# A change to a kernel

A Trainium2 kernel in Tile for eight cores. Each change is traced through the code before it is run; then its result is given, and at the end why.

## The inputs

From the reference program:

~~~python
kernel_name = 'mk_audio_tower_d1_tok_audfeat1024_r4_880198'
~~~

The reference program's inputs, by name, type and shape, before any split over the cores:

~~~text
x: bfloat16 [8, 750, 256]
L0_tok_conv_w: bfloat16 [256, 256, 2]
L0_tok_conv_b: bfloat16 [256]
L0_tok_ln_gamma: bfloat16 [256]
L0_tok_ln_beta: bfloat16 [256]
L0_attn_W_qkv: bfloat16 [256, 3072]
L0_attn_W_out: bfloat16 [1024, 256]
L0_ffn_router_w: bfloat16 [256, 8]
L0_ffn_router_b: bfloat16 [8]
L0_ffn_w1: bfloat16 [8, 256, 2048]
L0_ffn_b1: bfloat16 [8, 2048]
L0_ffn_w2: bfloat16 [8, 1024, 256]
L0_ffn_b2: bfloat16 [8, 256]
~~~

## The kernel

This version passes the check below.

~~~python
from contextlib import ExitStack
import concourse.bass as bass
from concourse import mybir
from concourse.libnrt import PhysicalAddress, get_dma_mask_from_physical, logical_to_physical_core_id
BF = mybir.dt.bfloat16
F32 = mybir.dt.float32
F16 = mybir.dt.float16
I32 = mybir.dt.int32
ALU = mybir.AluOpType
ACT = mybir.ActivationFunctionType
EngineType = mybir.EngineType
AX = mybir.AxisListType
P = 125
NT = 3
T = 375
NE = 8
CAP = 128
EPS = 1e-5
WORST = CAP
BASE = (0, T - 2 * CAP, T - CAP)
LAST = (NE - 3, NE - 2, NE - 1)
ROW = 512
OFF = [0, 0, 375]
def input_shard_spec():
    return {"x": (("core_a", "core_b", "hbm"), None, None)}
def kernel(tc, ins, outs):
    nc = tc.nc
    out = outs[0]
    x = ins["x"]
    with (
        tc.sbuf_pool(name="const", bufs=1) as cp,
        tc.sbuf_pool(name="work", bufs=2) as wp,
        tc.psum_pool(name="psm", bufs=4) as pm,
    ):
        es = ExitStack()
        pb = es.enter_context(tc.psum_pool(name="psb", bufs=2))
        ap_ = es.enter_context(tc.sbuf_pool(name="early", bufs=1))
        def mm_tile(shape, dtype=F32):
            return pm.tile(shape, dtype, name="mm", tag="mm")
        onesf = cp.tile([128, 128], BF, name="onesf")
        nc.vector.memset(onesf[:], 1.0)
        ident = cp.tile([128, 128], BF, name="ident")
        nc.gpsimd.affine_select(
            out=ident[:], in_=onesf[:], pattern=[[-1, 128]], compare_op=ALU.is_equal, fill=0.0, base=0,
            channel_multiplier=1,
        )
        half = cp.tile([128, 128], BF, name="half")
        nc.vector.tensor_scalar(out=half[:], in0=ident[:], scalar1=0.5, scalar2=None, op0=ALU.mult)
        neghalf = cp.tile([128, 1], F32, name="neghalf")
        nc.vector.memset(neghalf[:], -0.5)
        wsrc = cp.tile([128, 512], BF, name="wsrc")
        nc.vector.memset(wsrc[:], 0.0)
        def keep_warm(n, cols=512):
            for _ in range(n):
                w = pm.tile([128, 512], F32, name="mm", tag="mm")
                nc.tensor.matmul(w[:, 0:cols], lhsT=wsrc[:, 0:128], rhs=wsrc[:, 0:cols], start=True, stop=True)
        warm_act = cp.tile([1, 1], F32, name="warm_act")
        nc.vector.memset(warm_act[:], 0.0)
        nc.scalar.activation(out=warm_act[:], in_=warm_act[:], func=ACT.Exp)
        rows = cp.tile([128, 768], BF, name="rows")
        nc.vector.memset(rows[:], 0.0)
        xv = x[0, :, :].flatten().rearrange("(c p f) -> p c f", c=NT, p=P)
        x_sb = ap_.tile([P, NT, 512], BF, name="x_sb")
        cw_sb = ap_.tile([128, 2, 512], BF, name="cw_sb")
        nc.sync.dma_start(
            out=cw_sb[:],
            in_=ins["L0_tok_conv_w"][:, :, :].flatten().rearrange("(c p f) -> p c f", c=2, p=128),
        )
        nc.sync.dma_start(out=x_sb[:, 0, :], in_=xv[:, 0, :])
        nc.sync.dma_start(out=x_sb[:, 1:3, :], in_=xv[:, 1:3, :])
        nc.sync.dma_start(out=rows[0:1, 0:256], in_=ins["L0_tok_conv_b"][None, :])
        nc.sync.dma_start(out=rows[0:1, 256:512], in_=ins["L0_tok_ln_gamma"][None, :])
        nc.sync.dma_start(out=rows[0:1, 512:768], in_=ins["L0_tok_ln_beta"][None, :])
        wqkv = ap_.tile([128, 2, 3072], BF, name="wqkv")
        wqv = ins["L0_attn_W_qkv"].rearrange("(k p) f -> p k f", p=128)
        for s3 in (0, 1, 2):
            nc.sync.dma_start(out=wqkv[:, :, s3 * 1024:(s3 + 1) * 1024], in_=wqv[:, :, s3 * 1024:(s3 + 1) * 1024])
        rbp = cp.tile([128, 1, NE], BF, name="rbp")
        nc.gpsimd.memset(rbp[:], 0.0)
        nc.gpsimd.dma_start(out=rbp[0:1, 0, :], in_=ins["L0_ffn_router_b"][None, :])
        wout = cp.tile([128, 8, 256], BF, name="wout")
        nc.sync.dma_start(out=wout[:], in_=ins["L0_attn_W_out"].rearrange("(k p) f -> p k f", p=128))
        rw = cp.tile([128, 2, 8], BF, name="rw")
        nc.sync.dma_start(out=rw[:], in_=ins["L0_ffn_router_w"].rearrange("(k p) f -> p k f", p=128))
        b1s = cp.tile([128, 2048], BF, name="b1s")
        nc.gpsimd.memset(b1s[:], 0.0)
        nc.sync.dma_start(out=b1s[0:8, :], in_=ins["L0_ffn_b1"][:, :])
        b2s = cp.tile([8, 256], BF, name="b2s")
        nc.sync.dma_start(out=b2s[:], in_=ins["L0_ffn_b2"][:, :])
        w1 = cp.tile([128, NE, 2, 2048], BF, name="w1")
        w2 = cp.tile([128, NE, 8, 256], BF, name="w2")
        for e in range(NE):
            nc.sync.dma_start(
                out=w1[:, e, :, :], in_=ins["L0_ffn_w1"][e, :, :].rearrange("(k p) f -> p k f", p=128)
            )
            nc.sync.dma_start(
                out=w2[:, e, :, :], in_=ins["L0_ffn_w2"][e, :, :].rearrange("(k p) f -> p k f", p=128)
            )
        ut = cp.tile([128, 128], BF, name="ut")
        nc.gpsimd.affine_select(
            out=ut[:], in_=onesf[:], pattern=[[1, 128]], compare_op=ALU.is_gt, fill=0.0, base=0,
            channel_multiplier=-1,
        )
        iota = cp.tile([128, NE * CAP], F16, name="iota")
        nc.gpsimd.iota(iota[:], pattern=[[1, NE * CAP]], base=0, channel_multiplier=0,
                       allow_small_or_imprecise_dtypes=True)
        iem8 = cp.tile([128, NE], F32, name="iem8")
        nc.gpsimd.iota(iem8[:], pattern=[[1, NE]], base=-8, channel_multiplier=0,
                       allow_small_or_imprecise_dtypes=True)
        eoff = cp.tile([128, NT, NE], BF, name="eoff")
        nc.gpsimd.memset(eoff[:], 0.0)
        nc.gpsimd.iota(eoff[0:1, :, :], pattern=[[0, NT], [CAP, NE]], base=0, channel_multiplier=0,
                       allow_small_or_imprecise_dtypes=True)
        pidx = cp.tile([128, NT], F32, name="pidx")
        for j in range(NT):
            nc.gpsimd.iota(pidx[:, j:j + 1], pattern=[[0, 1]], base=BASE[j], channel_multiplier=1,
                           allow_small_or_imprecise_dtypes=True)
        ecap = cp.tile([128, NE], F32, name="ecap")
        nc.gpsimd.iota(ecap[:], pattern=[[CAP, NE]], base=0, channel_multiplier=0,
                       allow_small_or_imprecise_dtypes=True)
        ut8 = cp.tile([8, NE], F16, name="ut8")
        nc.gpsimd.tensor_copy(ut8[:], ut[0:8, 0:8])
        identh = cp.tile([128, 128], F16, name="identh")
        nc.gpsimd.tensor_copy(identh[:], ident[:])
        cwt = ap_.tile([128, 2, 2, 256], BF, name="cwt")
        xt = ap_.tile([128, NT, 4, P], BF, name="xt")
        def x_transpose(c):
            tp = mm_tile([128, 4, 128], BF)
            for q in range(4):
                nc.tensor.transpose(tp[:, q, 0:P], x_sb[:, c, q * 128:(q + 1) * 128], ident[0:P, 0:P])
            (nc.scalar.copy if c else nc.vector.tensor_copy)(xt[:, c, :, :], tp[:, :, 0:P])
        cbig = pb.tile([P, 2, 512], F32, name="cbig", tag="big")
        cbig2 = pb.tile([P, 2, 512], F32, name="cbig", tag="big")
        cps = [cbig[:, 0, 0:256], cbig2[:, 0, 0:256], mm_tile([P, 256])[:]]
        def conv(c):
            ps = cps[c]
            for k in range(2):
                for ih in range(2):
                    q = k * 2 + ih
                    nc.tensor.matmul(ps, lhsT=xt[:, c, q, :], rhs=cwt[:, k, ih, :], start=(q == 0), stop=False,
                                     skip_group_check=(q != 0))
                    nc.tensor.matmul(ps[:, ih * 128:(ih + 1) * 128], lhsT=xt[:, c, q, :], rhs=half[:],
                                     start=False, stop=False, skip_group_check=True)
            nc.tensor.matmul(ps, lhsT=onesf[:, 0:P], rhs=rows[:, 0:256], start=False, stop=True)
        with tc.manual_schedule(engines={EngineType.PE}):
            keep_warm(4)
            keep_warm(1, 256)
            cwv = cw_sb[:].rearrange("p c (i k) -> p c k i", k=2)
            for k in range(2):
                tp = mm_tile([128, 2, 256], BF)
                for ih in range(2):
                    for oc in range(2):
                        nc.tensor.transpose(
                            tp[:, ih, oc * 128:(oc + 1) * 128], cwv[:, oc, k, ih * 128:(ih + 1) * 128], ident[:]
                        )
                (nc.vector.tensor_copy if k else nc.scalar.copy)(cwt[:, k, :, :], tp[:])
            gb = cp.tile([128, 512], F32, name="gb")
            g_ps = mm_tile([128, 512])
            x_transpose(0)
            keep_warm(1, 256)
            x_transpose(1)
            conv(0)
            nc.tensor.matmul(g_ps[:], lhsT=onesf[:], rhs=rows[:, 256:768], start=True, stop=True)
            nc.scalar.copy(gb[:], g_ps[:])
            conv(1)
            x_transpose(2)
            conv(2)
            keep_warm(13)
        class LN:
            def __init__(self, src):
                self.src = src
            def stats(self):
                self.st = wp.tile([P, nc.vector.BN_STATS_DIM], F32, name="st", bufs=4)
                nc.vector.bn_stats(out=self.st[:], in_=self.src)
            def aggr(self, pool_eps=True):
                mv = wp.tile([P, nc.vector.BN_AGGR_DIM], F32, name="mv", bufs=6)
                nc.vector.bn_aggr(out=mv[:], in_=self.st[:])
                rstd = wp.tile([P, 1], F32, name="rstd", bufs=6)
                (nc.gpsimd if pool_eps else nc.vector).tensor_scalar(
                    out=rstd[:], in0=mv[:, 1:2], scalar1=EPS, scalar2=None, op0=ALU.add)
                self.pow = nc.gpsimd.tensor_tensor(out=rstd[:], in0=rstd[:], in1=neghalf[0:P, :], op=ALU.pow)
                self.mu, self.rstd = mv[:, 0:1], rstd[:]
            def apply(self, dst):
                nc.vector.tensor_scalar(out=dst, in0=self.src, scalar1=self.mu, scalar2=self.rstd,
                                        op0=ALU.subtract, op1=ALU.mult)
            def apply_act(self, dst):
                nb = wp.tile([P, 1], F32, name="nb", bufs=3)
                nc.gpsimd.tensor_scalar(out=nb[:], in0=self.mu, scalar1=self.rstd, scalar2=-1.0,
                                        op0=ALU.mult, op1=ALU.mult)
                nc.scalar.activation(out=dst, in_=self.src, func=ACT.Identity, bias=nb[:], scale=self.rstd)
        def transpose_to(dstT, src, c):
            tp = mm_tile([128, 2, 128], BF)
            for k in range(2):
                nc.tensor.transpose(tp[:, k, 0:P], src[0:P, c, k * 128:(k + 1) * 128], ident[0:P, 0:P])
            nc.scalar.copy(dstT[:, :, c * P:(c + 1) * P], tp[:, :, 0:P])
        h = cp.tile([P, NT, 256], F32, name="h")
        n1 = ap_.tile([P, NT, 256], BF, name="n1")
        nT = ap_.tile([128, 2, T], BF, name="nT")
        la = [LN(cps[c]) for c in range(NT)]
        lb = [LN(h[:, c, :]) for c in range(NT)]
        t1s = [wp.tile([P, 256], F32, name="t1", bufs=3) for c in range(NT)]
        def ln_t(c):
            nc.vector.scalar_tensor_tensor(out=t1s[c][:], in0=cps[c], scalar=la[c].mu, in1=gb[0:P, 0:256],
                                           op0=ALU.subtract, op1=ALU.mult)
        def ln_h(c):
            nc.vector.scalar_tensor_tensor(out=h[:, c, :], in0=t1s[c][:], scalar=la[c].rstd,
                                           in1=gb[0:P, 256:512], op0=ALU.mult, op1=ALU.add)
        vaug = cp.tile([P, NT, 16, 65], BF, name="vaug")
        nc.gpsimd.memset(vaug[:, :, :, 64:65], 1.0)
        qk = cp.tile([128, 2, 8, T], BF, name="qk")
        def qk_proj(hp):
            for s in range(2):
                ps = mm_tile([128, T])
                for k in range(2):
                    col = s * 1024 + hp * 128
                    nc.tensor.matmul(ps[:], lhsT=wqkv[:, k, col:col + 128], rhs=nT[:, k, :], start=(k == 0),
                                     stop=(k == 1))
                (nc.scalar.copy if s == 0 else nc.vector.tensor_copy)(qk[:, s, hp, :], ps[:])
        def v_proj(c, half_):
            ps = mm_tile([P, 512])
            for k in range(2):
                col = 2048 + half_ * 512
                nc.tensor.matmul(ps[:], lhsT=nT[:, k, c * P:(c + 1) * P], rhs=wqkv[:, k, col:col + 512],
                                 start=(k == 0), stop=(k == 1))
            (nc.scalar.copy if half_ == 0 else nc.vector.tensor_copy)(
                vaug[:, c, half_ * 8:(half_ + 1) * 8, 0:64], ps[:].rearrange("p (h d) -> p h d", d=64))
        with tc.manual_schedule(engines={EngineType.DVE, EngineType.Pool, EngineType.PE}):
            la[0].stats()
            la[0].aggr(False)
            ln_t(0)
            la[1].stats()
            la[1].aggr()
            ln_h(0)
            ln_t(1)
            lb[0].stats()
            lb[0].aggr(False)
            la[2].stats()
            la[2].aggr()
            ln_h(1)
            ln_t(2)
            lb[1].stats()
            lb[0].apply_act(n1[:, 0, :])
            transpose_to(nT, n1, 0)
            lb[1].aggr(False)
            ln_h(2)
            lb[2].stats()
            lb[2].aggr(False)
            lb[1].apply(n1[:, 1, :])
            v_proj(0, 0)
            transpose_to(nT, n1, 1)
            lb[2].apply(n1[:, 2, :])
            v_proj(0, 1)
            transpose_to(nT, n1, 2)
            v_proj(1, 0)
            qk_proj(0)
            v_proj(1, 1)
            hhi = ap_.tile([P, NT, 256], BF, name="hhi")
            hlo = ap_.tile([P, NT, 256], BF, name="hlo")
            for c in range(NT):
                nc.gpsimd.tensor_copy(hhi[:, c, :], h[:, c, :])
                nc.gpsimd.tensor_tensor(out=hlo[:, c, :], in0=h[:, c, :], in1=hhi[:, c, :], op=ALU.subtract)
        O = ap_.tile([P, NT, 1024], BF, name="O")
        OT = cp.tile([128, 8, T], BF, name="OT")
        rall = cp.tile([P, 8, 2, 3, 1], F32, name="rall")
        pts = {}
        pta = [ap_.tile([P, 2, 512], BF, name=f"pta{i}") for i in range(3)]
        ptb = [ap_.tile([P, 2, 256], BF, name=f"ptb{i}") for i in range(3)]
        for a_, b_ in zip(pta, ptb):
            nc.gpsimd.memset(a_[:, :, 500:512], 0.0)
            nc.gpsimd.memset(b_[:, :, 250:256], 0.0)
        def qk_block(dst, hp, j):
            lo = j * P
            for hh in range(2):
                b = hh * 64
                nc.tensor.matmul(dst[:, hh, :], lhsT=qk[b:b + 64, 1, hp, lo:lo + P], rhs=qk[b:b + 64, 0, hp, lo:T],
                                 start=True, stop=True)
        def mask(blk):
            nc.gpsimd.affine_select(out=blk, in_=blk, pattern=[[0, 2], [1, P]], compare_op=ALU.is_ge, fill=0.0,
                                    base=0, channel_multiplier=-1)
        def scores_02(hp):
            pt = pts[hp][0]
            sc = pb.tile([P, 2, 512], F32, name="sc", tag="big")
            qk_block(sc[:, :, 0:375], hp, 0)
            qk_block(sc[:, :, 375:500], hp, 2)
            nc.scalar.activation(out=pt[:, :, 0:500], in_=sc[:, :, 0:500], func=ACT.Exp, scale=0.125)
            mask(pt[:, :, 0:P])
            mask(pt[:, :, 375:375 + P])
        def scores_1(hp):
            pts[hp] = pta[hp % 3], ptb[hp % 3]
            pt1 = pts[hp][1]
            sc = pb.tile([P, 2, 512], F32, name="sc", tag="big")
            qk_block(sc[:, :, 0:250], hp, 1)
            nc.scalar.activation(out=pt1[:, :, 0:250], in_=sc[:, :, 0:250], func=ACT.Exp, scale=0.125)
            mask(pt1[:, :, 0:P])
        def attend(hp):
            pt, pt1 = pts.pop(hp)
            av = mm_tile([128, 2, 3, 65])
            for hh in range(2):
                for i in range(3):
                    for j in range(i + 1):
                        o = OFF[j] + (i - j) * P
                        nc.tensor.matmul(av[:, hh, i, :], lhsT=(pt1 if j == 1 else pt)[:, hh, o:o + 128], rhs=vaug[:, j, hp * 2 + hh, :],
                                         start=(j == 0), stop=(j == i))
            r = rall[:, hp, :, :, :]
            nc.vector.reciprocal(r, av[0:P, :, :, 64:65])
            nc.vector.tensor_tensor(
                out=O[:, :, hp * 128:(hp + 1) * 128].rearrange("p i (h d) -> p h i d", h=2),
                in0=av[0:P, :, :, 0:64], in1=r.to_broadcast([P, 2, 3, 64]), op=ALU.mult,
            )
        def o_transpose(hp, src, act=False):
            tp = mm_tile([128, 3, 128], BF)
            for i in range(3):
                nc.tensor.transpose(tp[:, i, 0:P], src[0:P, i, hp * 128:(hp + 1) * 128], ident[0:P, 0:P])
            (nc.scalar.copy if act else nc.vector.tensor_copy)(OT[:, hp, :].rearrange("p (i t) -> p i t", i=3), tp[:, :, 0:P])
        h2 = cp.tile([P, NT, 256], F32, name="h2")
        n2 = cp.tile([128, NT, 256], BF, name="n2")
        nc.gpsimd.memset(n2[:], 0.0)
        slot = cp.tile([128, NT, 1], F32, name="slot")
        nc.gpsimd.memset(slot[:], -1.0)
        n2T = cp.tile([128, 2, T], BF, name="n2T")
        b1T = cp.tile([128, 16, NE], F32, name="b1T")
        wps = []
        def b1_transpose():
            tp = mm_tile([128, 16, 16], BF)
            for m in range(16):
                nc.tensor.transpose(tp[:, m, 0:8], b1s[0:8, m * 128:(m + 1) * 128], ident[0:8, 0:8])
            nc.vector.tensor_copy(b1T[:], tp[:, :, 0:8])
        def out_proj(c, hps_, first=False):
            if first:
                nc.tensor.matmul(wps[c], lhsT=ident[0:P, 0:P], rhs=hhi[:, c, :], start=True, stop=False)
                nc.tensor.matmul(wps[c], lhsT=ident[0:P, 0:P], rhs=hlo[:, c, :], start=False, stop=False)
            for hp in hps_:
                nc.tensor.matmul(wps[c], lhsT=OT[:, hp, c * P:(c + 1) * P], rhs=wout[:, hp, :], start=False,
                                 stop=(hp == 7))
        with tc.manual_schedule(engines={EngineType.PE}):
            scores_1(0)
            scores_02(0)
            qk_proj(1)
            v_proj(2, 0)
            v_proj(2, 1)
            qk_proj(2)
            for hp in range(7):
                scores_1(hp + 1)
                scores_02(hp + 1)
                if hp < 5:
                    qk_proj(hp + 3)
                if hp == 6:
                    scr = cp.tile([1, 1], F32, name="scr")
                    nc.scalar.activation(out=scr[:], in_=pts[7][0][0:1, 0, 490:491], func=ACT.Sigmoid)
                attend(hp)
                if hp:
                    o_transpose(hp - 1, O)
                if hp == 5:
                    b1_transpose()
            wob = pb.tile([P, 2, 512], F32, name="wob", tag="big")
            wob2 = pb.tile([P, 2, 512], F32, name="wob", tag="big")
            wps += [wob[:, 0, 0:256], wob2[:, 0, 0:256], mm_tile([P, 256])[:]]
            out_proj(0, range(6), True)
            attend(7)
            o_transpose(6, O, True)
            out_proj(1, range(6), True)
            o_transpose(7, O)
            out_proj(0, (6,))
            out_proj(1, (6,))
            out_proj(2, (), True)
            out_proj(0, (7,))
            out_proj(1, (7,))
            out_proj(2, range(8))
            lc = [LN(wps[c]) for c in range(NT)]
            mv2 = cp.tile([P, NT, nc.vector.BN_AGGR_DIM], F32, name="mv2")
            rs2 = cp.tile([P, NT], F32, name="rs2")
            def rstd2(lo, hi):
                nc.vector.tensor_scalar(out=rs2[:, lo:hi], in0=mv2[:, lo:hi, 1], scalar1=EPS, scalar2=None, op0=ALU.add)
                return nc.gpsimd.tensor_tensor(out=rs2[:, lo:hi], in0=rs2[:, lo:hi],
                                               in1=neghalf[0:P, :].to_broadcast([P, hi - lo]), op=ALU.pow)
            with tc.manual_schedule(engines={EngineType.DVE, EngineType.Activation}):
                lc[0].stats()
                lc[1].stats()
                for c in range(NT):
                    if c == 2:
                        lc[c].stats()
                    nc.vector.bn_aggr(out=mv2[:, c, :], in_=lc[c].st[:])
                    nc.scalar.copy(h2[:, c, :], wps[c])
                    lc[c].src, lc[c].mu, lc[c].rstd = h2[:, c, :], mv2[:, c, 0:1], rs2[:, c:c + 1]
                    if c:
                        last_pow = rstd2(*((0, 2) if c == 1 else (2, 3)))
                es.close()
                lp_ = es.enter_context(tc.sbuf_pool(name="late", bufs=1, reuse_waits="tile"))
                pl = es.enter_context(tc.psum_pool(name="psl", bufs=1, reuse_waits="tile"))
                hgs = [pl.tile([128, 4, CAP], F32, name=f"hg{i}") for i in range(2)]
                has = [pl.tile([128, 4, CAP], F32, name=f"ha{i}") for i in range(2)]
                def zero_fill(t_):
                    nc.tensor.matmul(t_[:].rearrange("p a b -> p (a b)"), lhsT=wsrc[:, 0:128], rhs=wsrc[:], start=True,
                                     stop=True)
                for t_ in hgs + has + has[0:1]:
                    zero_fill(t_)
                for c in range(NT):
                    lc[c].apply(n2[0:P, c, :])
                    transpose_to(n2T, n2, c)
            lg = mm_tile([P, NT, NE])
            for c in range(NT):
                nc.tensor.matmul(lg[:, c, :], lhsT=onesf[:, 0:P], rhs=rbp[:, 0, :], start=True, stop=False)
                for k in range(2):
                    nc.tensor.matmul(lg[:, c, :], lhsT=n2T[:, k, c * P:(c + 1) * P], rhs=rw[:, k, :], start=False,
                                     stop=(k == 1))
            g2 = [mm_tile([128, 4, CAP]) for _ in range(2)]
            for t_ in g2:
                zero_fill(t_)
        okm = cp.tile([P, 48], F32, name="okm")
        rflat = rall[:].rearrange("p a b c d -> p (a b c d)")
        nc.gpsimd.tensor_scalar(out=okm[:], in0=rflat, scalar1=1e-25, scalar2=None, op0=ALU.is_ge)
        okm2 = cp.tile([P, 48], F32, name="okm2")
        nc.gpsimd.tensor_scalar(out=okm2[:], in0=rflat, scalar1=1e25, scalar2=None, op0=ALU.is_le)
        nc.gpsimd.tensor_tensor(out=okm[:], in0=okm[:], in1=okm2[:], op=ALU.mult)
        bad = cp.tile([P, 1], F32, name="bad")
        nc.vector.tensor_reduce(out=bad[:], in_=okm[:], axis=AX.X, op=ALU.min)
        badb = cp.tile([P, 1], BF, name="badb")
        nc.gpsimd.tensor_scalar(out=badb[:], in0=bad[:], scalar1=-512.0, scalar2=512.0, op0=ALU.mult, op1=ALU.add)
        oh = cp.tile([P, NT, NE], BF, name="oh")
        i8 = iem8[0:P, None, :].to_broadcast([P, NT, NE])
        def top1(lg):
            mx = wp.tile([P, NT, 1], F32, name="mx")
            nc.vector.tensor_reduce(out=mx[:], in_=lg[:], axis=AX.X, op=ALU.max)
            ge = wp.tile([P, NT, NE], F32, name="ge")
            nc.vector.tensor_tensor(out=ge[:], in0=lg[:], in1=mx[:].to_broadcast([P, NT, NE]), op=ALU.is_ge)
            nc.vector.tensor_tensor(out=ge[:], in0=ge[:], in1=i8, op=ALU.mult)
            idx = wp.tile([P, NT, 1], F32, name="idx")
            nc.vector.tensor_reduce(out=idx[:], in_=ge[:], axis=AX.X, op=ALU.min)
            nc.vector.tensor_tensor(out=oh[:], in0=i8, in1=idx[:].to_broadcast([P, NT, NE]), op=ALU.is_equal)
        mx1 = cp.tile([P, NT, 1], F32, name="mx1")
        nc.vector.tensor_reduce(out=mx1[:], in_=lg[:], axis=AX.X, op=ALU.max)
        nc.vector.tensor_tensor(out=oh[:], in0=lg[:], in1=mx1[:].to_broadcast([P, NT, NE]), op=ALU.is_ge)
        cnt = mm_tile([1, NE])
        cum = mm_tile([P, NT, NE])
        cntT = hgs[0][0:NE, 0, 0:1]
        with tc.manual_schedule(engines={EngineType.PE}):
            nc.tensor.matmul(cum[:], lhsT=onesf[:, 0:P], rhs=eoff[:], start=True, stop=False)
            nc.tensor.matmul(cnt[:], lhsT=onesf[0:P, 0:1], rhs=badb[:].to_broadcast([P, NE]), start=True, stop=False)
            for c in range(NT):
                nc.tensor.matmul(cnt[:], lhsT=onesf[0:P, 0:1], rhs=oh[:, c, :], start=False, stop=(c == 2))
            nc.tensor.matmul(cum[:, 1:3, :], lhsT=onesf[0:P, 0:P], rhs=oh[:, 0:2, :], start=False, stop=False,
                             skip_group_check=True)
            nc.tensor.matmul(cum[:, 2, :], lhsT=onesf[0:P, 0:P], rhs=oh[:, 0, :], start=False, stop=False,
                             skip_group_check=True)
            nc.tensor.matmul(cum[:], lhsT=ut[0:P, 0:P], rhs=oh[:], start=False, stop=True)
            for c in range(NT):
                nc.tensor.matmul(cntT, lhsT=oh[:, c, :], rhs=onesf[0:P, 0:1], start=(c == 0), stop=(c == 2))
            g3 = [mm_tile([128, 4, CAP]) for _ in range(2)]
            for t_ in has + g3:
                zero_fill(t_)
        worst = lp_.tile([1, 1], I32, name="worst")
        cnt_i = lp_.tile([1, NE], I32, name="cnt_i")
        cnt_f = lp_.tile([1, NE], F32, name="cnt_f")
        csum = lp_.tile([1, 2], F32, name="csum")
        nc.vector.tensor_scalar(out=cnt_i[:], in0=cnt[:], scalar1=1.0, scalar2=float(CAP), op0=ALU.max, op1=ALU.min)
        rk = cp.tile([P, NT, NE], F32, name="rk")
        nc.vector.tensor_tensor(out=rk[:], in0=cum[:], in1=oh[:], op=ALU.mult)
        nc.vector.tensor_reduce(out=slot[0:P, :, :], in_=rk[:], axis=AX.X, op=ALU.add)
        regs = [nc.tensor.alloc_register(name=f"cnt{e}") for e in range(NE)]
        one_r = nc.tensor.alloc_register(name="one")
        nc.tensor.reg_mov(one_r, 1)
        sreg = [nc.tensor.shape_register(e) for e in range(NE)]
        eng = nc.scalar
        rr = [eng.alloc_register(name=f"acnt{e}") for e in range(NE)]
        one = eng.alloc_register(name="aone")
        eng.reg_mov(one, 1)
        asr = [eng.shape_register(e) for e in range(NE)]
        for g in range(2):
            gs = slice(g * 4, g * 4 + 4)
            nc.tensor.load(regs[gs], cnt_i[0:1, gs])
            nc.tensor.move_shape(sreg[gs], [[(one_r, r), (one_r, one_r), (one_r, one_r), (one_r, one_r)]
                                            for r in regs[gs]])
            eng.load(rr[gs], cnt_i[0:1, gs])
            eng.move_shape(asr[gs], [[(one, r), (one, one), (one, one), (one, one)] for r in rr[gs]])
        perm = lp_.tile([128, NT, NE * CAP], BF, name="perm")
        xg = lp_.tile([128, 2, NE * CAP], BF, name="xg")
        pieces = ((0, 2), (2, 5), (5, 8))
        for e0, e1 in pieces:
            cs = slice(e0 * CAP, e1 * CAP)
            for c in range(NT):
                nc.vector.tensor_scalar(out=perm[:, c, cs], in0=iota[:, cs], scalar1=slot[:, c, :], scalar2=None,
                                        op0=ALU.is_equal)
        def gather(i):
            e0, e1 = pieces[i]
            for k in range(2):
                ps = ((hgs[1], has[1]), g2, g3)[i][k]
                for e in range(e0, e1):
                    for c in range(NT):
                        nc.tensor.matmul(ps[:, e - e0, :].shape_from_register(sreg[e]),
                                         lhsT=n2[:, c, k * 128:(k + 1) * 128],
                                         rhs=perm[:, c, e * CAP:(e + 1) * CAP].shape_from_register(sreg[e]),
                                         start=(c == 0), stop=(c == NT - 1))
                (nc.vector.tensor_copy if k and i else nc.scalar.copy)(
                    xg[:, k, e0 * CAP:e1 * CAP], ps[:, 0:e1 - e0, :].rearrange("p a b -> p (a b)"))
        nc.vector.tensor_copy(cnt_f[:], cnt[:])
        cntb = lp_.tile([NE, 1], F16, name="cntb")
        nc.vector.tensor_copy(cntb[:], cntT)
        permT = lp_.tile([128, NT, T], BF, name="permT")
        ohT = lp_.tile([8, NT, P], BF, name="ohT")
        slot16 = lp_.tile([P, NT, 1], F16, name="slot16")
        slotb = lp_.tile([128, T], F16, name="slotb")
        off_i = lp_.tile([1, NE], I32, name="off_i")
        def sorted_slots():
            ps = mm_tile([P, NE])
            nc.tensor.matmul(ps[:], lhsT=cntb[:].to_broadcast([NE, P]), rhs=ut8[:], start=True, stop=True)
            nc.vector.tensor_scalar(out=off_i[:], in0=ps[0:1, :], scalar1=0.0, scalar2=float(T), op0=ALU.max,
                                    op1=ALU.min)
            so = wp.tile([P, 1, NE], F32, name="so")
            nc.vector.tensor_tensor(out=so[:, 0, :], in0=ps[:], in1=ecap[0:P, :], op=ALU.subtract)
            sd = wp.tile([P, NT, NE], F32, name="sd")
            nc.vector.tensor_tensor(out=sd[:], in0=oh[:], in1=so[:].to_broadcast([P, NT, NE]), op=ALU.mult)
            sr = wp.tile([P, NT, 1], F32, name="sr")
            nc.vector.tensor_reduce(out=sr[:], in_=sd[:], axis=AX.X, op=ALU.add)
            return nc.vector.tensor_tensor(out=slot16[:], in0=sr[:], in1=slot[0:P, :, :], op=ALU.add)
        def perm_transposed():
            ps = mm_tile([128, T])
            for c in range(NT):
                nc.tensor.matmul(ps[:, c * P:(c + 1) * P], lhsT=slot16[:, c, :].to_broadcast([P, 128]),
                                 rhs=identh[0:P, 0:P], start=True, stop=True)
            nc.scalar.copy(slotb[:], ps[:])
            for j in range(NT):
                nc.gpsimd.tensor_scalar(out=permT[:, j, :], in0=slotb[:], scalar1=pidx[:, j:j + 1], scalar2=None,
                                        op0=ALU.is_equal)
        def oh_transpose():
            tp = mm_tile([8, NT, 128], BF)
            for c in range(NT):
                nc.tensor.transpose(tp[:, c, 0:P], oh[:, c, :], ident[0:P, 0:P])
            nc.vector.tensor_copy(ohT[:], tp[:, :, 0:P])
        ths = [lp_.tile([128, 4, CAP], F32, name=f"th{i}") for i in range(2)]
        with tc.issue_after(last_pow.ins):
            for t_ in ths:
                nc.gpsimd.memset(t_[:], 0.0)
        every = lp_.tile([P, NT, 8, 256], BF, name="every")
        fin = lp_.tile([P, NT, 256], BF, name="fin")
        eoh = lp_.tile([128, NE, CAP], BF, name="eoh")
        yT = lp_.tile([128, 2, ROW], BF, name="yT")
        Y = [lp_.tile([128, 256], BF, name=f"Y{j}") for j in range(NT)]
        with tc.issue_after(last_pow.ins):
            nc.gpsimd.memset(eoh[:], 1.0)
            nc.gpsimd.affine_select(out=eoh[:], in_=eoh[:], pattern=[[-1, NE], [0, CAP]], compare_op=ALU.is_equal,
                                    fill=0.0, base=0, channel_multiplier=1)
            nc.gpsimd.memset(yT[:], 0.0)
        zs, Ys = {}, {}
        def up(e, hf):
            if hf == 0:
                zs[e] = wp.tile([128, 8, CAP], BF, name="z")
            z, hg, ha, th = zs[e], hgs[hf], has[hf], ths[hf]
            rhs = [xg[:, k, e * CAP:(e + 1) * CAP].shape_from_register(sreg[e]) for k in range(2)]
            oner = eoh[:, e, :].shape_from_register(sreg[e])
            for ag, hps in ((1, hg), (0, ha)):
                for m in range(4):
                    col = ag * 1024 + (hf * 4 + m) * 128
                    dst = hps[:, m, :].shape_from_register(sreg[e])
                    for k in range(2):
                        nc.tensor.matmul(dst, lhsT=w1[:, e, k, col:col + 128], rhs=rhs[k], start=(k == 0),
                                         stop=(k == 1 and (ag == 1 or hf * 4 + m >= 6)))
                    if ag == 0 and hf * 4 + m < 6:
                        nc.tensor.matmul(dst, lhsT=b1s[:, col:col + 128], rhs=oner, start=False, stop=True)
            for m in range(4):
                nc.scalar.activation(out=th[:, m, :].shape_from_register(asr[e]),
                                     in_=hg[:, m, :].shape_from_register(asr[e]), func=ACT.Sigmoid,
                                     bias=b1T[:, 8 + hf * 4 + m, e:e + 1])
            w = 4 - hf * 2
            nc.vector.tensor_tensor(out=z[:, hf * 4:hf * 4 + w, :], in0=ha[:, 0:w, :], in1=th[:, 0:w, :], op=ALU.mult)
            for m in range(w, 4):
                nc.vector.scalar_tensor_tensor(out=z[:, hf * 4 + m, :], in0=ha[:, m, :],
                                               scalar=b1T[:, hf * 4 + m, e:e + 1], in1=th[:, m, :], op0=ALU.add,
                                               op1=ALU.mult)
        def down(e):
            z = zs.pop(e)
            for d in range(2):
                for m in range(8):
                    nc.tensor.matmul(yps[:, d, :].shape_from_register(sreg[e]),
                                     lhsT=w2[:, e, m, d * 128:(d + 1) * 128],
                                     rhs=z[:, m, :].shape_from_register(sreg[e]), start=(m == 0), stop=(m == 7))
            nc.scalar.copy(yT[:, :, bass.ds(offs[e], CAP)], yps[:])
        def to_rows(j):
            ps = mm_tile([128, 2, 128], BF)
            for d in range(2):
                nc.tensor.transpose(ps[:, d, :], yT[:, d, BASE[j]:BASE[j] + CAP], ident[:])
            nc.vector.tensor_copy(Y[j][:], ps[:].rearrange("p a b -> p (a b)"))
        def combine(j):
            n = BASE[j + 1] - BASE[j] if j < 2 else CAP
            for c in (2, 0, 1):
                nc.tensor.matmul(fps[c], lhsT=permT[0:n, j, c * P:(c + 1) * P], rhs=Y[j][0:n, :], start=False,
                                 stop=(j == 2), skip_group_check=(c < 2))
        with tc.manual_schedule(engines={EngineType.PE}):
            gather(0)
            gather(1)
            for e in range(NE):
                up(e, 0)
                if e == 0:
                    gather(2)
                    s16 = sorted_slots()
                if e - 2 == LAST[0]:
                    to_rows(0)
                up(e, 1)
                if e == 0:
                    perm_transposed()
                    oh_transpose()
                    with tc.issue_after(s16.ins):
                        nc.vector.tensor_reduce(out=csum[:, 0:1], in_=cnt_f[:], axis=AX.X, op=ALU.add)
                        nc.vector.tensor_reduce(out=csum[:, 1:2], in_=cnt_f[:], axis=AX.X, op=ALU.max)
                        nc.vector.tensor_scalar(out=worst[:], in0=csum[:, 0:1], scalar1=float(CAP - T), scalar2=csum[:, 1:2], op0=ALU.add,
                                                op1=ALU.max)
                if e == 1:
                    yps = mm_tile([128, 2, CAP])
                    nc.tensor.matmul(yps[:].rearrange("p a b -> p (a b)"), lhsT=wsrc[:, 0:128], rhs=wsrc[:, 0:256],
                                     start=True, stop=True)
                    f01, f2 = mm_tile([P, 2, 256]), mm_tile([P, 256])
                    fps = [f01[:, 0, :], f01[:, 1, :], f2[:]]
                    nc.tensor.matmul(f01[:].rearrange("p a b -> p (a b)"), lhsT=wsrc[:, 0:P], rhs=wsrc[:], start=True,
                                     stop=True)
                    for c in range(NT):
                        nc.tensor.matmul(fps[c], lhsT=ohT[:, c, :], rhs=b2s[:], start=(c == 2), stop=False,
                                         skip_group_check=(c < 2))
                if e == 1:
                    _, offs = nc.values_load_multi_w_load_instructions(
                        off_i[:], engines={EngineType.Activation}, min_val=0, max_val=T,
                        skip_runtime_bounds_check_because="clamped to this range when written")
                if e >= 1:
                    down(e - 1)
                if e - 2 == LAST[0]:
                    combine(0)
            to_rows(1)
            down(NE - 1)
            combine(1)
            to_rows(2)
            combine(2)
            for c in (2, 0, 1):
                nc.vector.tensor_tensor(out=fin[:, c, :], in0=fps[c], in1=h2[:, c, :], op=ALU.add)
        def guarded_attention(O_):
            for hp in range(8):
                for hh in range(2):
                    b, hd = hh * 64, hp * 2 + hh
                    for i in range(NT):
                        W = (i + 1) * P
                        ps = mm_tile([P, T])
                        nc.tensor.matmul(ps[:, 0:W], lhsT=qk[b:b + 64, 0, hp, i * P:W], rhs=qk[b:b + 64, 1, hp, 0:W],
                                         start=True, stop=True)
                        sc = wp.tile([P, T], F32, name="gsc")
                        nc.scalar.mul(sc[:, 0:W], ps[:, 0:W], 0.125)
                        nc.gpsimd.affine_select(out=sc[:, i * P:W], in_=sc[:, i * P:W], pattern=[[-1, P]],
                                                compare_op=ALU.is_ge, fill=-1e30, base=0, channel_multiplier=1)
                        nm = wp.tile([P, 1], F32, name="gnm")
                        nc.vector.tensor_reduce(out=nm[:], in_=sc[:, 0:W], axis=AX.X, op=ALU.max)
                        nc.vector.tensor_scalar(out=nm[:], in0=nm[:], scalar1=-1.0, scalar2=None, op0=ALU.mult)
                        sm = wp.tile([P, 1], F32, name="gsm")
                        pr = wp.tile([P, T], BF, name="gpr")
                        nc.scalar.activation(out=pr[:, 0:W], in_=sc[:, 0:W], func=ACT.Exp, bias=nm[:])
                        tp = mm_tile([128, NT, 128], BF)
                        for j in range(i + 1):
                            nc.tensor.transpose(tp[0:P, j, 0:P], pr[:, j * P:(j + 1) * P], ident[0:P, 0:P])
                        prT = wp.tile([P, NT, P], BF, name="gprT")
                        nc.scalar.copy(prT[:, 0:i + 1, :], tp[0:P, 0:i + 1, 0:P])
                        av = mm_tile([P, 65])
                        for j in range(i + 1):
                            nc.tensor.matmul(av[:], lhsT=prT[:, j, :], rhs=vaug[:, j, hd, :], start=(j == 0),
                                             stop=(j == i))
                        nc.vector.reciprocal(sm[:], av[:, 64:65])
                        nc.vector.tensor_scalar(out=O_[0:P, i, hd * 64:(hd + 1) * 64], in0=av[:, 0:64], scalar1=sm[:],
                                                scalar2=None, op0=ALU.mult)
                o_transpose(hp, O_)
        zg = perm[:].rearrange("p a b -> p (a b)")[:, 0:8 * T].rearrange("p (m t) -> p m t", m=8)
        def general(fin):
            guarded_attention(perm)
            lgs = wp.tile([P, NT, NE], F32, name="glg")
            for c in range(NT):
                ps = mm_tile([P, 256])
                for hp in range(8):
                    nc.tensor.matmul(ps[:], lhsT=OT[:, hp, c * P:(c + 1) * P], rhs=wout[:, hp, :], start=(hp == 0),
                                     stop=(hp == 7))
                nc.vector.tensor_tensor(out=h2[:, c, :], in0=ps[:], in1=h[:, c, :], op=ALU.add)
                ln = LN(h2[:, c, :])
                ln.stats()
                ln.aggr()
                ln.apply(n2[0:P, c, :])
                transpose_to(n2T, n2, c)
                ps = mm_tile([P, NE])
                nc.tensor.matmul(ps[:], lhsT=onesf[:, 0:P], rhs=rbp[:, 0, :], start=True, stop=False)
                for k in range(2):
                    nc.tensor.matmul(ps[:], lhsT=n2T[:, k, c * P:(c + 1) * P], rhs=rw[:, k, :], start=False,
                                     stop=(k == 1))
                nc.vector.tensor_copy(lgs[:, c, :], ps[:])
            top1(lgs)
            ohf = wp.tile([P, NT, NE], F32, name="goh")
            nc.vector.tensor_copy(ohf[:], oh[:])
            z = zg
            for e in range(NE):
                for m in range(8):
                    pa, pg = mm_tile([128, T]), mm_tile([128, T])
                    for ps, col in ((pg, 1024 + m * 128), (pa, m * 128)):
                        for k in range(2):
                            nc.tensor.matmul(ps[:], lhsT=w1[:, e, k, col:col + 128], rhs=n2T[:, k, :], start=(k == 0),
                                             stop=(k == 1))
                    sg = wp.tile([128, T], F32, name="gsg")
                    nc.scalar.activation(out=sg[:], in_=pg[:], func=ACT.Sigmoid, bias=b1T[:, 8 + m, e:e + 1])
                    nc.vector.scalar_tensor_tensor(out=z[:, m, :], in0=pa[:], scalar=b1T[:, m, e:e + 1], in1=sg[:],
                                                   op0=ALU.add, op1=ALU.mult)
                for c in range(NT):
                    ps = mm_tile([P, 256])
                    nc.tensor.matmul(ps[:], lhsT=ident[0:8, e:e + 1].to_broadcast([8, P]), rhs=b2s[:], start=True,
                                     stop=False)
                    for m in range(8):
                        nc.tensor.matmul(ps[:], lhsT=z[:, m, c * P:(c + 1) * P], rhs=w2[:, e, m, :], start=False,
                                         stop=(m == 7))
                    nc.vector.scalar_tensor_tensor(out=h2[:, c, :], in0=ps[:], scalar=ohf[:, c, e:e + 1],
                                                   in1=h2[:, c, :], op0=ALU.mult, op1=ALU.add)
            for c in range(NT):
                nc.gpsimd.tensor_copy(fin[:, c, :], h2[:, c, :])
        wv = nc.values_load(worst[0:1, 0:1], min_val=0, max_val=1 << 20,
                            skip_runtime_bounds_check_because="only compared, never an address")
        with tc.If(wv > WORST, preferred_fallthrough_block=False):
            general(fin)
        ov = out.rearrange("r (c p) d -> p c r d", p=P)
        with tc.collective(replica_groups=[list(range(8))], shared_outs=[every[:]], sems=NT) as cc:
            for arm in tc.SwitchCoreId([EngineType.Pool, EngineType.SP], n=128):
                me = arm.pa.phys
                base = arm.logical - arm.logical % 8
                rank = arm.logical % 8
                if rank:
                    dst = logical_to_physical_core_id(base)
                    pa = PhysicalAddress.from_phys(dst, node_id=arm.node_id_4)
                    for c in (2, 0, 1):
                        cc.remote_dma(
                            every[:, c, rank, :], fin[:, c, :], remote_sem=cc.sems[c], pid=pa.pnc,
                            routing_id=pa.rid, dma_engine_mask=get_dma_mask_from_physical(me, dst),
                        )
                else:
                    cc.wait_entry_barrier(synchronizes=[every[:]])
                    nc.sync.dma_start(out=ov[:, :, 0, :], in_=fin[:])
                    for c in (2, 0, 1):
                        inc = 0
                        for r in range(1, 8):
                            m = get_dma_mask_from_physical(logical_to_physical_core_id(base + r), me)
                            inc += bin(m).count("1")
                        cc.wait_inc(cc.sems[c], inc, acquire=[every[:, c, 1:8, :]])
                        nc.sync.dma_start(out=ov[:, c, 1:8, :], in_=every[:, c, 1:8, :])
        es.close()
~~~

## The check

Each version is built for the chip and then run in the instruction-level simulator with its race detector on. The run must end, and the outputs must be finite and agree with the reference within bounds. A version can fail by a data race, a semaphore race, a deadlock, NaN or inf, wrong values, a read of memory that it has not written, or a refusal by the build. The simulator fills memory that was never written with NaN and refuses most reads of bytes that still belong to an earlier tile. Tile gives a tile its slot at its first write; tiles of one tag take their slots in the order in which the code first writes them, while other ready work may be reordered; a deadlock over slots is found when the kernel is built.

## Change 1, to the kernel above

~~~diff
--- before.py
+++ after.py
@@ -478,7 +478,7 @@
         for e0, e1 in pieces:
             cs = slice(e0 * CAP, e1 * CAP)
             for c in range(NT):
-                nc.vector.tensor_scalar(out=perm[:, c, cs], in0=iota[:, cs], scalar1=slot[:, c, :], scalar2=None,
+                last_perm = nc.vector.tensor_scalar(out=perm[:, c, cs], in0=iota[:, cs], scalar1=slot[:, c, :], scalar2=None,
                                         op0=ALU.is_equal)
         def gather(i):
             e0, e1 = pieces[i]
@@ -501,17 +501,18 @@
         slotb = lp_.tile([128, T], F16, name="slotb")
         off_i = lp_.tile([1, NE], I32, name="off_i")
         def sorted_slots():
-            ps = mm_tile([P, NE])
-            nc.tensor.matmul(ps[:], lhsT=cntb[:].to_broadcast([NE, P]), rhs=ut8[:], start=True, stop=True)
-            nc.vector.tensor_scalar(out=off_i[:], in0=ps[0:1, :], scalar1=0.0, scalar2=float(T), op0=ALU.max,
-                                    op1=ALU.min)
+            ps = has[0][0:P, 0, 0:NE]
+            nc.tensor.matmul(ps, lhsT=cntb[:].to_broadcast([NE, P]), rhs=ut8[:], start=True, stop=True)
             so = wp.tile([P, 1, NE], F32, name="so")
-            nc.vector.tensor_tensor(out=so[:, 0, :], in0=ps[:], in1=ecap[0:P, :], op=ALU.subtract)
             sd = wp.tile([P, NT, NE], F32, name="sd")
-            nc.vector.tensor_tensor(out=sd[:], in0=oh[:], in1=so[:].to_broadcast([P, NT, NE]), op=ALU.mult)
             sr = wp.tile([P, NT, 1], F32, name="sr")
-            nc.vector.tensor_reduce(out=sr[:], in_=sd[:], axis=AX.X, op=ALU.add)
-            return nc.vector.tensor_tensor(out=slot16[:], in0=sr[:], in1=slot[0:P, :, :], op=ALU.add)
+            with tc.issue_after(last_perm.ins):
+                nc.vector.tensor_scalar(out=off_i[:], in0=has[0][0:1, 0, 0:NE], scalar1=0.0, scalar2=float(T), op0=ALU.max,
+                                        op1=ALU.min)
+                nc.vector.tensor_tensor(out=so[:, 0, :], in0=ps, in1=ecap[0:P, :], op=ALU.subtract)
+                nc.vector.tensor_tensor(out=sd[:], in0=oh[:], in1=so[:].to_broadcast([P, NT, NE]), op=ALU.mult)
+                nc.vector.tensor_reduce(out=sr[:], in_=sd[:], axis=AX.X, op=ALU.add)
+                return nc.vector.tensor_tensor(out=slot16[:], in0=sr[:], in1=slot[0:P, :, :], op=ALU.add)
         def perm_transposed():
             ps = mm_tile([128, T])
             for c in range(NT):
@@ -541,6 +542,8 @@
                                     fill=0.0, base=0, channel_multiplier=1)
             nc.gpsimd.memset(yT[:], 0.0)
         zs, Ys = {}, {}
+        def pe_bias(e):
+            return 8 if e < NE - 1 else 6
         def up(e, hf):
             if hf == 0:
                 zs[e] = wp.tile([128, 8, CAP], BF, name="z")
@@ -553,14 +556,14 @@
                     dst = hps[:, m, :].shape_from_register(sreg[e])
                     for k in range(2):
                         nc.tensor.matmul(dst, lhsT=w1[:, e, k, col:col + 128], rhs=rhs[k], start=(k == 0),
-                                         stop=(k == 1 and (ag == 1 or hf * 4 + m >= 6)))
-                    if ag == 0 and hf * 4 + m < 6:
+                                         stop=(k == 1 and (ag == 1 or hf * 4 + m >= pe_bias(e))))
+                    if ag == 0 and hf * 4 + m < pe_bias(e):
                         nc.tensor.matmul(dst, lhsT=b1s[:, col:col + 128], rhs=oner, start=False, stop=True)
             for m in range(4):
                 nc.scalar.activation(out=th[:, m, :].shape_from_register(asr[e]),
                                      in_=hg[:, m, :].shape_from_register(asr[e]), func=ACT.Sigmoid,
                                      bias=b1T[:, 8 + hf * 4 + m, e:e + 1])
-            w = 4 - hf * 2
+            w = min(4, pe_bias(e) - hf * 4)
             nc.vector.tensor_tensor(out=z[:, hf * 4:hf * 4 + w, :], in0=ha[:, 0:w, :], in1=th[:, 0:w, :], op=ALU.mult)
             for m in range(w, 4):
                 nc.vector.scalar_tensor_tensor(out=z[:, hf * 4 + m, :], in0=ha[:, m, :],
@@ -573,7 +576,7 @@
                     nc.tensor.matmul(yps[:, d, :].shape_from_register(sreg[e]),
                                      lhsT=w2[:, e, m, d * 128:(d + 1) * 128],
                                      rhs=z[:, m, :].shape_from_register(sreg[e]), start=(m == 0), stop=(m == 7))
-            nc.scalar.copy(yT[:, :, bass.ds(offs[e], CAP)], yps[:])
+            nc.vector.tensor_copy(yT[:, :, bass.ds(offs[e], CAP)], yps[:])
         def to_rows(j):
             ps = mm_tile([128, 2, 128], BF)
             for d in range(2):
@@ -585,17 +588,17 @@
                 nc.tensor.matmul(fps[c], lhsT=permT[0:n, j, c * P:(c + 1) * P], rhs=Y[j][0:n, :], start=False,
                                  stop=(j == 2), skip_group_check=(c < 2))
         with tc.manual_schedule(engines={EngineType.PE}):
+            s16 = sorted_slots()
             gather(0)
             gather(1)
             for e in range(NE):
                 up(e, 0)
                 if e == 0:
                     gather(2)
-                    s16 = sorted_slots()
                 if e - 2 == LAST[0]:
                     to_rows(0)
                 up(e, 1)
-                if e == 0:
+                if e == 2:
                     perm_transposed()
                     oh_transpose()
                     with tc.issue_after(s16.ins):
@@ -607,6 +610,7 @@
                     yps = mm_tile([128, 2, CAP])
                     nc.tensor.matmul(yps[:].rearrange("p a b -> p (a b)"), lhsT=wsrc[:, 0:128], rhs=wsrc[:, 0:256],
                                      start=True, stop=True)
+                if e == 3:
                     f01, f2 = mm_tile([P, 2, 256]), mm_tile([P, 256])
                     fps = [f01[:, 0, :], f01[:, 1, :], f2[:]]
                     nc.tensor.matmul(f01[:].rearrange("p a b -> p (a b)"), lhsT=wsrc[:, 0:P], rhs=wsrc[:], start=True,
@@ -616,7 +620,7 @@
                                          skip_group_check=(c < 2))
                 if e == 1:
                     _, offs = nc.values_load_multi_w_load_instructions(
-                        off_i[:], engines={EngineType.Activation}, min_val=0, max_val=T,
+                        off_i[:], engines={EngineType.DVE}, min_val=0, max_val=T,
                         skip_runtime_bounds_check_because="clamped to this range when written")
                 if e >= 1:
                     down(e - 1)
~~~

### Trace

1. The diff, hunk by hunk.
   - `last_perm` names the last of the nine DVE `tensor_scalar` writes into `perm`.
   - `sorted_slots` drops its `mm` tile for `has[0][0:P, 0, 0:NE]` (8 fp32 columns, 125 partitions of `has[0]`'s bank). Its five DVE instructions go under `tc.issue_after(last_perm.ins)`.
   - `pe_bias(e)` is 8 for e = 0..6 and 6 for e = 7. It decides `stop`, the bias matmul and `w` in `up`.
   - `down` copies `yps` to `yT` on VectorE instead of ScalarE.
   - `s16 = sorted_slots()` moves ahead of `gather(0)`. `perm_transposed`, `oh_transpose` and the `worst` code move from e == 0 to e == 2.
   - `f01`, `f2` and their seeds move from e == 1 to e == 3; `yps` stays at e == 1.
   - The offset registers load on `EngineType.DVE`.

2. New names. `last_perm` is bound in the loop over `pieces` and kept at trip (5,8), c = 2, before `sorted_slots` is called. Its type is what an engine call returns; `last_pow.ins` and `s16.ins` use the same attribute. The `return` inside the `with` leaves the block normally. `pe_bias` is defined above `up`.

3. Does the early `sorted_slots` matmul have its inputs? `lhsT=cntb[:]` is written by `nc.vector.tensor_copy(cntb[:], cntT)`, traced before the call. `cntT` is `hgs[0][0:NE, 0, 0:1]`, closed by the three `oh` matmuls in the earlier PE block. `ut8` is filled by Pool near the start. K = 8 and both operands are F16. All are written first.

4. Can PE standing at this matmul form a cycle? It waits for `cntb`, on DVE. That copy needs only `cntT`. The nine `perm` writes need `slot` and `iota`, hence `oh`, from VectorE, and `cum`, also finished on PE earlier. The five DVE instructions after `last_perm` need the matmul and `slot`. `gather(0)` needs `perm`, which needs nothing from `sorted_slots`. The manual order covers PE only, so DVE may take `cntb` before or after `perm`. No edge returns.

5. Sharing `has[0]`. On PE the order is `zero_fill` in `for t_ in has + g3`, then this matmul, then `up(0, 0)` with `ha = has[0]`. `gather(0)` uses `hgs[1], has[1]`; the other pieces use `g2` and `g3`, so the bank lies idle between. DVE reads it for `off_i` and `so`; the `up(0,0)` matmuls overwrite it. That is a write after a read on a tracked tile, so Tile inserts the wait. No bank conflict arises from it.

6. Do leftover offsets in columns 0..7 harm `up(0,0)`? Take cnt = 1. Column 0 is rewritten with `start=True`; columns 1..7 keep prefix sums, finite and at most 375 on ordinary counts. DVE reads all of `ha[:, 0:w, :]` times `th`, which was memset to 0, and stores finite values in `z`. `down` reads `z[:, m, :].shape_from_register(sreg[e])`, column 0 only. The leftovers never reach `yps`. Partitions 125..127 keep the zeros of `zero_fill`: by the Trainium skill's PSUM page, `first_mm` clears bits and not data.

7. Bias groups, by hand.
   - e = 0, hf = 1, m = 3: index 7 < 8, so k = 1 has `stop=False` and the bias matmul closes with `stop=True`. Its column is 896..1023 of `b1s`, inside 2048. `w = min(4, 8-4) = 4`, and `range(4, 4)` is empty, so bias enters once.
   - e = 3 gives the same.
   - e = 7, hf = 0: `w = min(4, 6) = 4`. At hf = 1, `w = 2`; m = 0,1 take PE bias, and m = 2,3 stop at k = 1 and take `b1T`.

   `b1s` rows 8..127 are zero and `eoh` is one-hot, so the sum is row e exactly. Each group in the bank ends before the next `start` clears the bits. Values agree with the former path.

8. The VectorE copy in `down`. Source `yps` is fp32 PSUM, [128, 2, 128]; destination is bf16 SBUF with one PSUM input. The start is `offs[e]` elements, a multiple of 2 bytes as the SBUF page asks. Largest end is 375 + 128 = 503, within `ROW` = 512. The read covers every column because `yps` is zero-filled through `rhs=wsrc[:, 0:256]`. Is the register on the right engine? The load names `EngineType.DVE` and the only users of `offs` are these DVE copies. `off_i` is clamped to 0..375 and written before the load is traced; Tile supplies the wait.

9. Overlapping `yT` writes. Expert e writes 128 columns, whose tail expert e+1 must overwrite. All eight copies write the same tile at runtime offsets, in traced order 0..7, so they are write-after-write dependent, and the Pool memset precedes them. At e = 7, `to_rows(0)` is traced after `down(5)`, unchanged. The next `down` rewrites `yps` only after the DVE read, by dependency.

10. `mm` slots, four. Before the loop come `lg`, `g2` twice, `cum`, then `cnt` in the slot freed by `lg`, then `g3` twice in those freed by `cum` and `cnt`; the release of `cnt` needs the DVE `cnt_f` copy, which needs no later PE work. `gather(1)` and `gather(2)` free `g2` and `g3`. Then:
   - e = 1: `yps` (1 held).
   - e = 2: the `perm_transposed` tile and the `oh_transpose` tile, both released after their copies; 3 at most.
   - e = 3: `f01`, `f2`, giving 3 held to the end.
   - e = 7: `to_rows(0)` takes the fourth; `to_rows(1)` and `(2)` reuse it after the `Y` copies.

   The count never needs a fifth, and one fewer tile is written than before.

11. Moved reads. `ohT` is written at e = 2 and read by the `fps` seeds at e = 3. `permT` is written at e = 2 and read by `combine(0)` at e = 7, where `fps` exists. `worst` is written at e = 2 and loaded after the loop. `slot16` is written early and not rewritten. `offs` is bound at e = 1 before `down(0)`.

12. DVE issue edges. `issue_after(last_perm.ins)` points back to an earlier DVE instruction, and the `worst` edge points to `s16`, earlier still than its block. Neither can invert a dependency. The `z` tag has two buffers: `up(2, 0)` needs the slot of z[0], whose readers are in `down(0)`, already issued at e = 1.

13. Weighing. No fault was found. The riskiest new access is the reuse of `has[0]` for the prefix sums; it is closed by the tracked read before `up(0,0)` and by `z[:, m, :].shape_from_register(sreg[e])`, which hides leftovers. The second is the DVE write at `bass.ds(offs[e], CAP)`, closed by the clamp and the DVE load. What remains is the builder's handling of registers on VectorE. The forecast is a pass.

Verdict before the run: it passes the check (chance of passing: 88 in 100).

### Result

The version passed the check.

## Why change 1 passed

A near version deadlocked:

~~~text
concourse.bass_interp.DeadlockException: Deadlock detected!
Tile mm_962 (needed by I-963, InstMatmult from kernel.py::505) is waiting for a slot of tag 'mm' (without tag= or offset=, a tile's tag is its name) of pool 'psm' (bufs=4); all of that tag's slots are held by mm_869, mm_870, mm_902, mm_903.
If the tiles on a line above must be live at the same time, raise bufs= for their tag or give some of them another tag.
Core 0, ins I-967, InstTensorScalarPtr from kernel.py::510 deadlocked waiting for instruction I-963, InstMatmult from kernel.py::505 to complete in instruction I-967
[cut]
~~~

From that version to this one:

~~~diff
--- before.py
+++ after.py
@@ -502,13 +502,13 @@
         off_i = lp_.tile([1, NE], I32, name="off_i")
         def sorted_slots():
-            ps = mm_tile([P, NE])
-            nc.tensor.matmul(ps[:], lhsT=cntb[:].to_broadcast([NE, P]), rhs=ut8[:], start=True, stop=True)
+            ps = has[0][0:P, 0, 0:NE]
+            nc.tensor.matmul(ps, lhsT=cntb[:].to_broadcast([NE, P]), rhs=ut8[:], start=True, stop=True)
             so = wp.tile([P, 1, NE], F32, name="so")
             sd = wp.tile([P, NT, NE], F32, name="sd")
             sr = wp.tile([P, NT, 1], F32, name="sr")
             with tc.issue_after(last_perm.ins):
-                nc.vector.tensor_scalar(out=off_i[:], in0=ps[0:1, :], scalar1=0.0, scalar2=float(T), op0=ALU.max,
+                nc.vector.tensor_scalar(out=off_i[:], in0=has[0][0:1, 0, 0:NE], scalar1=0.0, scalar2=float(T), op0=ALU.max,
                                         op1=ALU.min)
-                nc.vector.tensor_tensor(out=so[:, 0, :], in0=ps[:], in1=ecap[0:P, :], op=ALU.subtract)
+                nc.vector.tensor_tensor(out=so[:, 0, :], in0=ps, in1=ecap[0:P, :], op=ALU.subtract)
                 nc.vector.tensor_tensor(out=sd[:], in0=oh[:], in1=so[:].to_broadcast([P, NT, NE]), op=ALU.mult)
                 nc.vector.tensor_reduce(out=sr[:], in_=sd[:], axis=AX.X, op=ALU.add)
~~~

The place where this could most easily have broken is the PSUM slot for the prefix-sum matmul, now that `s16 = sorted_slots()` stands ahead of `gather(0)` and `gather(1)`. By then the four `mm` buffers hold the two `g2` tiles and the two `g3` tiles, each zero-filled in an earlier PE block. Only `gather(1)` reads and ends `g2`, and only `gather(2)` ends `g3`. Both come later in the PE order fixed by `tc.manual_schedule(engines={EngineType.PE})`.

The near version wrote `ps = mm_tile([P, NE])` there. Its message says that mm_962, needed by matmul I-963, waits for a slot of tag 'mm' (bufs=4) held by mm_869, mm_870, mm_902 and mm_903. By the code those are the `g2` and `g3` pairs: they are the only `mm` tiles written by then whose last use is still ahead on PE. PE cannot reach the gathers that would free them, so I-967, the `off_i` clamp five lines below the matmul (505 and 510 in the message), waits too.

`ps = has[0][0:P, 0, 0:NE]` takes no `mm` slot. It uses a `psl` tile that is idle between its `zero_fill` and `up(0, 0)`; `gather(0)` uses only `hgs[1], has[1]`. In the kernel before change 1, `mm_tile([P, NE])` was safe because the call stood after `gather(2)`. The deciding rule comes from the code and the message: the tag `mm` has four slots, and PE keeps the written order.

The trace in hindsight. Steps 5 and 10 decided it. Step 5 shows that `has[0]` is idle until `up(0, 0)`, and step 10 that the `mm` count "never needs a fifth". Step 10 lists the tiles written before the loop but numbers the held slots only from e = 1, and does not say that `g2` and `g3` fill all four slots at the moved call; so the specific danger the near version met is covered but unnamed. The result settles the doubt left in step 13: the builder and simulator accept the register load on `EngineType.DVE` and the copy to `bass.ds(offs[e], CAP)`. It says nothing of a chip.

To carry over. When a PSUM-using call is moved earlier in a manually ordered engine stream, count the slots of its tag held at the new position, and check whether every tile that would free one is released only by instructions later in that same stream.
